# A change to a kernel

A Trainium2 kernel in raw Bass. Each change is traced through the code before it is run; then its result is given, and at the end why.

## The inputs

From the reference program:

~~~python
kernel_name = 'mk_conv_seq_d4_conv_nhwc128_f08b39'
~~~

The reference program's inputs, by name, type and shape:

~~~text
x: float32 [4, 64, 64, 128]
L0_conv_W1: float32 [3, 3, 128, 128]
L0_conv_b1: float32 [128]
L0_conv_W2: float32 [3, 3, 128, 256]
L0_conv_b2: float32 [256]
L0_conv_Wq: float32 [128, 4]
L0_conv_bq: float32 [4]
L0_conv_Wk: float32 [128, 4]
L0_conv_bk: float32 [4]
L0_conv_Wv: float32 [128, 16]
L0_conv_bv: float32 [16]
L0_conv_W3: float32 [128, 128]
L0_conv_b3: float32 [128]
L1_conv_gamma: float32 [1]
L2_conv_W_left: float32 [128, 128]
L2_conv_b_left: float32 [128]
L2_conv_W_right: float32 [128, 128]
L2_conv_b_right: float32 [128]
L2_conv_W_gate: float32 [128, 128]
L2_conv_b_gate: float32 [128]
L2_conv_W_eq: float32 [128, 128]
L2_conv_b_eq: float32 [128]
L2_conv_W_out: float32 [128, 128]
L2_conv_b_out: float32 [128]
L2_conv_ln_scale: float32 [128]
L2_conv_ln_bias: float32 [128]
L3_conv_gamma: float32 [1]
~~~

## The kernel

This version passes the check below. Parts that the changes do not touch are left out, as marked.

~~~python
import numpy as np
import concourse.bass as bass
from concourse import mybir
from contextlib import ExitStack
F32 = mybir.dt.float32
F32R = mybir.dt.float32r
BF16 = mybir.dt.bfloat16
ALU = mybir.AluOpType
ACT = mybir.ActivationFunctionType
AX = mybir.AxisListType
B, H, W, C = 4, 64, 64, 128
N = H * W
P = 128
DQK, DV, HEADS = 4, 16, 8
CHUNK = 512
CHUNKS = N // CHUNK
NG = B * CHUNKS
ROWS = CHUNK // W
TILES = CHUNK // P
TAPS = 9
STEPS = 3 * TAPS
HP, WP = H + 2, W + 2
IMG = HP * WP
NEG = -1e10
EPS_L = 1e-5
R = 2
GROUPS = 8
H2G = 4
NPOS = N // 2
# ... lines 30 to 36 stand in the diff
    return 0 <= g < NG
def lc(g):
    return g % CHUNKS
def pairs(g):
# ... lines 41 to 46 stand in the diff
    return range(n * (u - first) // (STEPS - first), n * (u - first + 1) // (STEPS - first))
def needs_below(g):
    return g + 1 if lc(g) < CHUNKS - 1 else g
MIRRORED = {(1, 0), (0, 2), (1, 2), (0, 3), (1, 3), (3, 2)}
KEPT = {(0, 1): 0, (2, 0): 1, (2, 1): 2, (3, 0): 3, (3, 1): 0, (2, 3): 0}
# ... lines 52 to 72 left out
PAIR = {item: 2 * (n % 2) for n, item in enumerate(ORDER)}
BEFORE = {item: ORDER[n - 2] if n >= 2 else None for n, item in enumerate(ORDER)}
def build_program(nc, x, W1, b1, W2, b2, Wq, bq, Wk, bk, Wv, bv, W3, b3, gamma1,
                  Wleft, bleft, Wright, bright, Wgate, bgate, Weq, beq, Wout, bout, ln_scale, ln_bias, gamma3, out):
    y0 = nc.dram_tensor("after_layer0", (B, H, W, C), F32, kind="Internal").ap()
    ctx = ExitStack()
    with ctx:
# ... lines 80 to 88 left out
        NB = 16
        bias = keep("bias", [P, NB])
        B1, B2A, B2B, QB, KB, BL, BG, BR, BO, G1, G3, BE, MQ, MQB, MK, MKB = range(NB)
        ln_s, ln_b = keep("ln_s", [P, C]), keep("ln_b", [P, C])
        zsum = keep("zsum", [P, 3, KT])
# ... lines 94 to 113 stand in the diff
            mpart = sa("mpart", [P, TILES, CHUNKS])
# ... lines 115 to 149 stand in the diff
        QTh, QTl = [t.rearrange("p (k i) -> p k i", i=2 * P) for t in (TH, TL)]
        Ph = pg[:, 0:2 * IHALF].rearrange("p (a n) -> p a n", a=2)
        Pl = pg[:, 2 * IHALF:4 * IHALF].rearrange("p (a n) -> p a n", a=2)
        Gh = pg[:, 0:2 * CHUNK].rearrange("p (a n) -> p a n", a=2)
        Gl = pg[:, 2 * CHUNK:4 * CHUNK].rearrange("p (a n) -> p a n", a=2)
        stash = res[:, 0:NPOS].rearrange("p (q n) -> p q n", n=CHUNK)
# ... lines 156 to 162 left out
        bA, bB, bC, bS, bT, bP = 0, 1, 2, 3, 5, 7
# ... lines 164 to 168 left out
        out_sent = sem("out_sent")
        xt_loaded = [sem(f"xt_loaded{i}") for i in range(2)]
# ... lines 171 to 178 left out
        S = {n: sem(n) for n in names_a + names_b}
        x_loaded = [sem(f"x_loaded{i}") for i in range(4)]
        xres_loaded = [sem(f"xres_loaded{i}") for i in range(4)]
        y0_stored = [sem(f"y0_stored{i}") for i in range(4)]
# ... lines 183 to 186 left out
        W3S = flat[:, TAPS * 2 * C + 6 * C:TAPS * 2 * C + 14 * C].rearrange("p (h o) -> p h o", o=C)
        weq = obuf[:, 3, 3, :]
        def image(plane, g):
            return plane[:, 1 + lc(g) * ROWS:1 + (lc(g) + 1) * ROWS, 1:1 + W]
        def rows(t):
            return t.rearrange("p (r w) -> p r w", w=W)
# ... lines 193 to 202 stand in the diff
            n = 0
            def load(dst, src):
                nonlocal n
                sp.dma_start(dst, src).then_inc(w_loaded, 16)
                n += 16
            def load_x(g):
                if g >= 4:
                    sp.wait_ge(S["x_transposed"], g - 3)
                sp.dma_start(xin[:, g % 4], pixels(x, g)).then_inc(x_loaded[g % 4], 16)
            def load_residual(g):
                if g >= 4:
                    sp.wait_ge(y0_stored[g % 4], 16 * (g // 4))
                else:
                    sp.wait_ge(dve_set, DVE_SET)
                sp.dma_start(obuf[:, g % 4], pixels(x, g)).then_inc(xres_loaded[g % 4], 16)
# ... lines 218 to 225 stand in the diff
            load(wqk[:, 0], Wq)
            load(wqk[:, 1], Wk)
            load(bqk[:, 0], bcast(bq, P, DQK))
            load(bqk[:, 1], bcast(bk, P, DQK))
            for q in range(4):
                load(W3S[q * G32:q * G32 + DV], W3.rearrange("(h d) o -> d h o", d=DV))
# ... lines 232 to 239 left out
            load(bias[:, B2A:B2A + 1], b2[0:C].rearrange("(c o) -> c o", o=1))
            load(bias[:, B2B:B2B + 1], b2[C:2 * C].rearrange("(c o) -> c o", o=1))
            load(bias[:, G1:G1 + 1], bcast(gamma1, P, 1))
            load(bias[:, G3:G3 + 1], bcast(gamma3, P, 1))
            load(bv_rep[:], bass.AP(tensor=bv.tensor, offset=bv.offset, ap=[[0, P], [0, TILES], [1, DV]]))
            load(b3_rep[:], bcast(b3, P, C))
# ... lines 246 to 254 stand in the diff
                    load_residual(s)
                if chunk_ok(s - 3):
# ... lines 257 to 270 stand in the diff
                    sp.wait_ge(S["x_pool"], 8 * b + 4 + g + 1)
                    sp.wait_ge(S["x_dve"], 8 * b + 4 + g + 1)
                    for r1 in range(R):
# ... lines 274 to 279 stand in the diff
        def _(pe):
            mm, tr = nc.tensor.matmul, nc.tensor.transpose
            def three(o, wh, wl, xh, xl, start, stop):
                mm(o, wh, xh, start=start, stop=False)
                mm(o, wh, xl, start=False, stop=False)
                return mm(o, wl, xh, start=False, stop=stop)
            def spread(o, v):
                for k in range(TILES):
                    last = tr(o[:, k * P:(k + 1) * P], v[:, k:k + 1].to_broadcast([P, P]), ident[:])
                return last
            def transpose_x(g):
                pe.wait_ge(x_loaded[g % 4], 16 * (g // 4 + 1))
                if g > 4:
                    pe.wait_ge(S["c1_ready"], g - 2)
                bank = xt_bank.get(g, bA)
                for t in range(TILES):
                    last = tr(psum[:, bank, t * P:(t + 1) * P], xin[:, g % 4, t, :], ident[:])
                last.then_inc(S["x_transposed"], 1)
            def conv1_tap(g, tap):
                bank = c1_bank.get(g, bA)
# ... lines 300 to 307 left out
                last = three(psum[:, bank, :], w1h[:, tap, :], w1l[:, tap, :],
# ... lines 309 to 311 left out
            def conv2_tap(g, tap, gate):
                bank = bB if gate else bC
# ... lines 314 to 324 left out
                last = three(psum[:, bank, :], w2h[:, tap, o:o + C], w2l[:, tap, o:o + C],
# ... lines 326 to 335 left out
            def project_values(g):
                if g >= 1:
                    pe.wait_ge(S["s_drained"], pairs_before(g))
                for t in range(TILES):
                    last = mm(psum[:, bS, t * G32:(t + 1) * G32], c3[:, t * P:(t + 1) * P], wv32[:], start=True, stop=True)
                last.then_inc(S["v_mm"], 1)
            def transpose_c3(g):
                pe.wait_ge(S["k_ready"], g + 1)
                for t in range(TILES):
                    last = tr(psum[:, bC, t * P:(t + 1) * P], c3[:, t * P:(t + 1) * P], ident[:])
                last.then_inc(S["ct_mm"], 1)
            def max_rows(g):
                pe.wait_ge(S["m_ready"], g + 1)
                pe.wait_ge(S["v_ready"], min(g + 2, NG))
                pe.wait_ge(S["s_drained"], pairs_before(g + 1))
                for t in range(TILES):
                    last = tr(psum[:, bS, t * P:(t + 1) * P], mstat[:, t, :], ident[:])
                last.then_inc(S["m_mm"], 1)
# ... lines 354 to 398 stand in the diff
                    pe.wait_ge(S["att_l"], g)
                e = pairs_before(g) + 2 * n
                pe.wait_ge(S["exp_done"], e + 2)
                key = g - lc(g) + n
                for q in range(4):
                    last = mm(psum[q * G32:(q + 1) * G32, bP, :], vaug[:, (key % VSLOTS) * TILES + q, :], prob[:, (e + q // 2) % 4, q % 2, :],
                              start=n == 0, stop=n == lc(g), tile_position=(0, q * G32))
                last.then_inc(S["pv_done"], 1)
            def attention_out(g):
                s = g + 3
                pe.wait_ge(S["att_l"], g + 1)
                if s < NG:
# ... lines 411 to 417 stand in the diff
                    ts_ = slice(t * P, (t + 1) * P)
                    mm(o, atth[:, ts_], mxh[:], start=True, stop=False)
                    mm(o, attl[:, ts_], mxh[:], start=False, stop=False)
# ... lines 421 to 433 stand in the diff
            for s in range(NG + 3):
                cm, ce, cy = s - 1, s - 2, s - 3
                for u in range(STEPS):
                    if u == 1 and chunk_ok(cy):
                        attend(cy, lc(cy))
                    if u == 2 and chunk_ok(ce):
                        max_rows(ce)
                    if u == 3 and s + 5 < NG:
# ... lines 442 to 466 stand in the diff
                    pe.wait_ge(S["p_ready"], 2 * KT * y + i + 1)
                elif kind == "qt":
                    pe.wait_ge(S["qtl_ready"], 8 * y + 2 * i + 2)
                elif kind == "rd":
                    pe.wait_ge(S["xn_ready"], 8 * (y + 1))
                elif kind == "z" and i == 0:
# ... lines 473 to 481 left out
            def positions(y, kk, bank):
                if y % 2 == 0:
                    pe.wait_ge(xt_loaded[y // 2 % 2], 32 * (y // 4 + 1))
                else:
                    pe.wait_ge(S["ln_ready"], GROUPS * (y // 2) + kk + 1)
                for k in range(2):
                    for r2 in range(R):
                        last = tr(psum[:, bank, (2 * k + r2) * P:(2 * k + r2 + 1) * P],
                                  xtv(y // 2)[:, r2, (2 * kk + k) * P:(2 * kk + k + 1) * P], ident[:])
                last.then_inc(S["qt_mm"], 1)
# ... lines 492 to 530 left out
            def energy(y, ih, j):
# ... lines 532 to 535 left out
                for q in range(2):
                    J, Q = j // TILES, 2 * ih + q
                    if (J, Q) in MIRRORED:
                        src_half, src_last = J // 2, TILES * Q + TILES - 1
                        pe.wait_ge(S["kept_done"], kept_before(y, src_half, src_last + 1))
                        for t in range(TILES):
                            last = tr(psum[:, pair + q, t * P:(t + 1) * P], store[KEPT[Q, J]][t][:, (j % TILES) * P:(j % TILES + 1) * P], ident[:])
                        continue
                    i0 = ih * IHALF + q * CHUNK
                    for r in range(R):
                        last = three(psum[:, pair + q, :], XNH[:, r, j * P:(j + 1) * P], XNL[:, r, j * P:(j + 1) * P],
                                     XNH[:, r, i0:i0 + CHUNK], XNL[:, r, i0:i0 + CHUNK], r == 0, r == 1)
                last.then_inc(S["e_mm"], 1)
            def apply(y, ih, j):
# ... lines 550 to 552 left out
                if j == 0 and ih == 0 and y % 2 == 1:
                    pe.wait_ge(S["z2_ready"], GROUPS * (y // 2 + 1))
                    pe.wait_ge(S["ot_ready"], GROUPS * (y // 2 + 1))
# ... lines 556 to 560 left out
                for r2 in range(R):
                    for q in range(2):
                        i0 = q * CHUNK
# ... lines 564 to 578 stand in the diff
                pair_transposed(y, 3)
                for s in range(GROUPS + 3):
                    if s < GROUPS:
                        p_ = slice(s * CHUNK, (s + 1) * CHUNK)
                        pair = pair_free(("lg", y, s))
                        pe.wait_ge(S["p_sum"], GROUPS * b + s + 1)
# ... lines 585 to 599 left out
                    if 0 <= f < GROUPS:
# ... lines 601 to 604 left out
                        for h in range(H2G):
                            last = tr(psum[:, 5, h * P:(h + 1) * P], oT[:, f % 2, h * P:(h + 1) * P], ident[:])
                        last.then_inc(S["ot_mm"], 1)
                    kk = s - 5
# ... lines 609 to 615 left out
        def _(act):
            a = nc.scalar.activation
            def elu_exp(g):
                act.wait_ge(S["elu_min"], g + 1)
                e = elu_at(g)
                a(e, e, ACT.Exp).then_inc(S["elu_exp"], 1)
            def elu_at(g):
                return {2: th[:, :], 3: ah[:, :], 4: c3[:, :]}.get(g, ebuf[:, g % 2, :]) if g < 5 else ebuf[:, g % 2, :]
            def elu_high(g):
                act.wait_ge(S["elu_read"], g + 1)
                a(image(xeh, g), rows(elu_at(g)), ACT.Copy).then_inc(S["xeh_ready"], 1)
            def c1_high(g):
                act.wait_ge(S["c1_mm"], g + 1)
                a(image(c1h, g), rows(psum[:, c1_bank.get(g, bA), :]), ACT.Identity, bias=bias[:, B1:B1 + 1]).then_inc(S["c1h_ready"], 1)
            def exp_pair(g, i):
                e = pairs_before(g) + i
# ... lines 632 to 645 stand in the diff
            a(sqh[:], sq[:, 0:5, :], ACT.Copy).then_inc(act_set, 1)
            a(mxh[:, 0:C], sq[:, 5, :], ACT.Copy).then_inc(act_set, 1)
            a(mxh[:, C:MC], densel[:], ACT.Copy).then_inc(act_set, 1)
# ... lines 649 to 651 left out
            for s in range(NG + 3):
                ce, cy = s - 2, s - 3
                for u in range(STEPS):
                    if u == 0 and s + 2 < NG:
                        c1_high(s + 2)
                    if u == 3 and chunk_ok(cy):
                        act.wait_ge(S["pv_done"], pairs_before(cy + 1) // 2)
                        if cy >= 1:
                            act.wait_ge(S["mh_mm"], cy)
                        a(atth[:], psum[:, bP, :], ACT.Copy).then_inc(S["att_h"], 1)
                    if u == 5 and s + 5 < NG:
# ... lines 663 to 670 stand in the diff
                            act.wait_ge(S["gate_mm"], s + 1)
                            if s == 0:
                                act.wait_ge(S["xe_ready"], 5)
                            a(th[:], psum[:, bB, :], ACT.Tanh, scale=0.5, bias=bias[:, B2B:B2B + 1]).then_inc(S["th_ready"], 1)
                        if u == 18:
                            act.wait_ge(S["value_mm"], s + 1)
                            a(ah[:], psum[:, bC, :], ACT.Identity, scale=0.5, bias=bias[:, B2A:B2A + 1]).then_inc(S["ah_ready"], 1)
# ... lines 678 to 680 left out
                        if u == 25:
                            act.wait_ge(S["qk_mm"], s + 1)
# ... lines 683 to 691 stand in the diff
                a(QTh[:, 2 * kk:2 * kk + 2, :], src, ACT.Copy).then_inc(S["qth_ready"], 1)
                for k in range(2):
                    n = 16 * y + 2 * kk + k
                    if n >= 4:
                        act.wait_ge(S["sq_ready"], n - 3)
                    a(square[:, n % 4], src[:, k], ACT.Square, accum_out=d2[:, 2 * kk + k:2 * kk + k + 1]).then_inc(S["sq_ready"], 1)
# ... lines 698 to 705 left out
            def spatial_layer(y):
                for ih in range(2):
                    for j in range(KT):
# ... lines 709 to 713 left out
                            act.wait_ge(S["kept_done"], kept_before(*tile_of(n - 1)))
# ... lines 715 to 735 left out
                        elif kind == "pt" and y % 2 == 0:
# ... lines 737 to 739 left out
                        for q in range(2):
                            a(stash[:, q], psum[:, 4 + q, :], ACT.Copy).then_inc(S["stash_act"], 1)
# ... lines 742 to 753 stand in the diff
                pair_high(y, 3)
                act.wait_ge(S["rs_mm"], b + 1)
                for r in range(R):
                    a(rs2[:, :, r], psum[:, 4, 0:H], ACT.Identity, scale=0.5, bias=bias[:, BR:BR + 1]).then_inc(S["rs_ready"], 1)
                for s in range(GROUPS + 3):
                    if s < GROUPS:
                        act.wait_ge(S["gt_mm"], GROUPS * b + s + 1)
# ... lines 761 to 775 left out
                    kk = s - 5
# ... lines 777 to 781 left out
        def _(dve):
            tt, ts, stt = nc.vector.tensor_tensor, nc.vector.tensor_scalar, nc.vector.scalar_tensor_tensor
            red = nc.vector.tensor_reduce
            def elu_at(g):
                return {2: th[:, :], 3: ah[:, :], 4: c3[:, :]}.get(g, ebuf[:, g % 2, :]) if g < 5 else ebuf[:, g % 2, :]
            def elu_min(g):
                dve.wait_ge(S["x_transposed"], g + 1)
                if g >= 5:
                    dve.wait_ge(S["xe_ready"], g - 1)
                ts(elu_at(g), psum[:, xt_bank.get(g, bA), :], 0.0, None, ALU.min).then_inc(S["elu_min"], 1)
            def elu(g):
                dve.wait_ge(S["elu_exp"], g + 1)
                e = elu_at(g)
                stt(e, e, -1.0, psum[:, xt_bank.get(g, bA), :], ALU.add, ALU.max).then_inc(S["elu_read"], 1)
            def c1_low(g):
# ... lines 797 to 808 stand in the diff
            dve.wait_ge(pool_set, POOL_SET)
            for w_, col, k in ((0, QB, 0.25), (1, KB, 1.0)):
                wide = sq[:, w_, :].rearrange("p (g c) -> p g c", c=G32)[:, :, 2:18].rearrange("p g (i d) -> p g i d", d=DQK)
                for i in range(4):
                    ts(wide[:, :, i, :], wqk[:, w_].unsqueeze(1).to_broadcast([P, 4, DQK]), k, None, ALU.mult).then_inc(dve_set, 1)
                sel = rowsel[:, :, 2:18].rearrange("p g (i d) -> p g i d", d=DQK)
                for g in range(4):
                    tt(seltmp[:, 4 * g:4 * g + 4, :], sel[:, g], bqk[:, w_].unsqueeze(1).to_broadcast([P, 4, DQK]), ALU.mult).then_inc(dve_set, 1)
# ... lines 817 to 841 left out
            for s in range(NG + 3):
                cm, ce, cy = s - 1, s - 2, s - 3
                for u in range(STEPS):
# ... lines 845 to 851 left out
                    if u == 4 and chunk_ok(cy):
                        dve.wait_ge(S["att_h"], cy + 1)
                        tt(attl[:], psum[:, bP, :], atth[:].bitcast(F32), ALU.subtract).then_inc(S["att_l"], 1)
                    if u == 5 and chunk_ok(cm):
                        dve.wait_ge(S["ct_mm"], cm + 1)
                        dve.wait_ge(S["xb_ready"], cm + 1)
                        o_ = obuf[:, cm % 4].rearrange("p t c -> p (t c)")
# ... lines 859 to 885 stand in the diff
                            dve.wait_ge(S["ah_ready"], s + 1)
                            if s >= 1:
# ... lines 888 to 891 left out
                            stt(c3[:], th[:], 1.0, ah[:], ALU.add, ALU.mult).then_inc(S["c3_ready"], 1)
                        if u == 26:
                            dve.wait_ge(S["tq_ready"], s + 1)
                            if s >= 3:
# ... lines 896 to 904 stand in the diff
                        dve.wait_ge(S["pv_done"], pairs_before(s - 2) // 2)
# ... lines 906 to 911 stand in the diff
                    dve.wait_ge(S["max_step"], 3 * cm + 1)
                    ts(mneg[:, 1, :], mneg[:, 0, :], -1.0, 1e9, ALU.mult, ALU.min).then_inc(S["max_step"], 1)
                    dve.wait_ge(S["max_step"], 3 * cm + 2)
                    nc.vector.tensor_copy(mnegh[:], mneg[:, 1, :]).then_inc(S["max_step"], 1)
                    dve.wait_ge(S["max_step"], 3 * cm + 3)
# ... lines 917 to 921 left out
            def positions_low(y, kk, bank):
                dve.wait_ge(S["qth_ready"], 8 * y + kk + 1)
                dve.wait_ge(S["sq_ready"], 16 * y + 2 * kk + 2)
                tt(QTl[:, 2 * kk:2 * kk + 2, :], psum[:, bank, :].rearrange("p (k i) -> p k i", k=2),
                   QTh[:, 2 * kk:2 * kk + 2, :].bitcast(F32), ALU.subtract).then_inc(S["qtl_ready"], 1)
# ... lines 927 to 946 left out
            def pair_low(y, i):
                for g in (2 * i, 2 * i + 1):
                    dve.wait_ge(S["pth_ready"], 4 * y + g + 1)
                    gs = slice(g * CHUNK, (g + 1) * CHUNK)
                    src = psum[:, PAIR[("pt", y, i)] + g % 2, :]
                    tt(TL[:, gs], src, TH[:, gs].bitcast(F32), ALU.subtract)
                    red(rpart[:, g, :], src.rearrange("p (h c r) -> p c h r", h=H2G, r=R), AX.XY, ALU.add).then_inc(S["p_sum"], 1)
            def spatial_layer(y, gcol):
# ... lines 955 to 987 left out
                for q in range(2, 4):
                    dve.wait_ge(S["zrow_copied"], 2 * y + q - 1)
                    for r2 in range(R):
                        tt(scaled[:, 2 * r2 + q - 2], psum[:, 4 + 2 * r2 + q - 2, :], zrow[:, q - 2], ALU.mult).then_inc(S["scaled_ready"], 1)
# ... lines 992 to 1004 stand in the diff
                pair_low(y, 3)
                dve.wait_ge(S["p_sum"], GROUPS * (b + 1))
                red(rsum[:], rpart[:, :, :].rearrange("p g c -> p c g"), AX.X, ALU.add).then_inc(S["rs_ready"], 1)
                rs_row = bcast_mid(rs2, H2G)
                dve.wait_ge(S["rs_ready"], 3 * b + 3)
                for s in range(GROUPS + 3):
# ... lines 1011 to 1022 left out
                    kk = s - 5
# ... lines 1024 to 1026 left out
                    if 0 <= f < GROUPS:
# ... lines 1028 to 1032 left out
                        for h in range(H2G):
                            ins = nc.vector.bn_stats(st[:, f % 2, h, :], z[:, h * C:(h + 1) * C])
# ... lines 1035 to 1038 left out
                        for h in range(H2G):
                            ins = nc.vector.bn_aggr(mv[:, f % 2, h, :], st[:, f % 2, h, :])
# ... lines 1041 to 1049 left out
        def _(gp):
# ... lines 1051 to 1112 left out
            def normalised_low(y, q0):
                for q in (q0, q0 + 1):
                    gp.wait_ge(S["xnh_ready"], 8 * y + 2 * q + 1)
                    xs = slice(q * CHUNK, (q + 1) * CHUNK)
                    tt(XNL[:, 0, xs], xn[:, 2 * q % 4], XNH[:, 0, xs].bitcast(F32), ALU.subtract).then_inc(S["xnl_pool"], 1)
            def spatial_layer(y):
                for ih in range(2):
                    for j in range(KT):
                        n = 2 * KT * y + KT * ih + j
# ... lines 1122 to 1127 stand in the diff
                            inverse_norm(y, 1)
                        if (ih, j) == (0, 5):
                            normalised_low(y, 2)
# ... lines 1131 to 1134 left out
                add_rows(y, 3)
            def add_rows(y, q):
                gp.wait_ge(S["scaled_ready"], 8 * y + 2 * q + 1)
# ... lines 1138 to 1145 stand in the diff
                inverse_norm(y, 0)
                normalised_low(y, 0)
                spatial_layer(y)
                for s in range(GROUPS + 4):
                    f = s - 1
                    if 0 <= f < GROUPS:
                        n = GROUPS * b + f
                        gp.wait_ge(S["gh_ready"], n + 1)
# ... lines 1154 to 1180 left out
OUT_SENT = 4 * R * 16
# ... lines 1182 to 1204 left out
~~~

## The check

Each version is built for the chip and then run in the instruction-level simulator with its race detector on. The run must end, and the outputs must be finite and agree with the reference within bounds. A version can fail by a data race, a semaphore race, a deadlock, NaN or inf, wrong values, a read of memory that it has not written, or a refusal by the build. The simulator fills memory that was never written with NaN and refuses most reads of bytes that still belong to an earlier tile.

## Change 1, to the kernel above

~~~diff
--- before.py
+++ after.py
@@ -30,7 +30,7 @@
 KT = NPOS // P
 IHALF = NPOS // 2
 G32 = 32
-KSLOTS = 5
+KSLOTS = 10
 VSLOTS = 10
 MC = C + 2
 def chunk_ok(g):
@@ -41,6 +41,12 @@
     return 2 * (lc(g) + 1)
 def pairs_before(g):
     return sum(pairs(i) for i in range(max(0, g)))
+def units(s):
+    return max([pairs(g) for g in (s - 1, s - 2) if chunk_ok(g)], default=0)
+def max_bank(g, i):
+    return 0 if g == NG - 1 and i % 2 else 3
+def exp_bank(g, i):
+    return 3 if g == NG - 1 and i % 2 else 5
 def share(n, u, first):
     if u < first:
         return range(0)
@@ -94,20 +100,31 @@
         with ExitStack() as one:
             def sa(name, shape, dt=F32):
                 return one.enter_context(nc.sbuf_tensor(name, shape, dt))
+            planes = sa("planes", [P, 4 * IMG + 8], F32R)
+            xeh, xel, c1h, c1l = [planes[:, i * IMG:(i + 1) * IMG].rearrange("p (r c) -> p r c", c=WP) for i in range(4)]
             w1h, w1l = sa("w1h", [P, TAPS, C], F32R), sa("w1l", [P, TAPS, C], F32R)
             w2h, w2l = sa("w2h", [P, TAPS, 2 * C], F32R), sa("w2l", [P, TAPS, 2 * C], F32R)
-            planes = sa("planes", [P, 4 * IMG + 8], F32R)
-            xeh, xel, c1h, c1l = [planes[:, i * IMG:(i + 1) * IMG].rearrange("p (r c) -> p r c", c=WP) for i in range(4)]
-            kop = sa("kop", [P, KSLOTS, CHUNK], F32R)
-            qop = sa("qop", [P, 3, CHUNK], F32R)
-            tq, tk = sa("tq", [P, CHUNK], F32R), sa("tk", [P, CHUNK], F32R)
-            vaug = sa("vaug", [P, VSLOTS * TILES, G32])
-            prob = sa("prob", [P, 4, 2, CHUNK])
             xin = sa("xin", [P, 4, TILES, C])
-            obuf = sa("obuf", [P, 4, TILES, C])
             ebuf = sa("ebuf_a", [P, 2, CHUNK])
             th, ah, c3 = sa("th", [P, CHUNK]), sa("ah", [P, CHUNK]), sa("c3", [P, CHUNK])
             c3h, c3l = sa("c3h", [P, CHUNK], F32R), sa("c3l", [P, CHUNK], F32R)
+            tq, tk = sa("tq", [P, CHUNK], F32R), sa("tk", [P, CHUNK], F32R)
+            identb = sa("identb", [P, P], BF16)
+            mask_q = sa("mask_q", [P, 2 * P], BF16)
+            mask_k = sa("mask_k", [P, CHUNK + 3 * P], BF16)
+            rowsel = sa("rowsel", [P, 4, G32])
+            seltmp = sa("seltmp", [P, 16, DQK])
+            wv32 = sa("wv32", [P, G32])
+            wqk = sa("wqk", [P, 2, DQK])
+            bqk = sa("bqk", [P, 2, DQK])
+            densel = sa("densel", [P, 2])
+            bv_rep = sa("bv_rep", [P, TILES, DV])
+            b3_rep = sa("b3_rep", [P, C])
+            kop = sa("kop", [P, KSLOTS, CHUNK], F32R)
+            qop = sa("qop", [P, 3, CHUNK], F32R)
+            vaug = sa("vaug", [P, VSLOTS * TILES, G32])
+            prob = sa("prob", [P, 4, 2, CHUNK])
+            obuf = sa("obuf", [P, 4, TILES, C])
             atth, attl = sa("atth", [P, CHUNK], F32R), sa("attl", [P, CHUNK], F32R)
             mxh, mxl = sa("mxh", [P, MC], F32R), sa("mxl", [P, MC], F32R)
             mstat = sa("mstat", [P, TILES, P])
@@ -115,35 +132,24 @@
             mneg = sa("mneg", [P, 2, TILES])
             mnegh = sa("mnegh", [P, TILES], F32R)
             rden = sa("rden_a", [P, TILES])
-            wv32 = sa("wv32", [P, G32])
-            identb = sa("identb", [P, P], BF16)
-            mask_q = sa("mask_q", [P, 2 * P], BF16)
-            mask_k = sa("mask_k", [P, CHUNK + 3 * P], BF16)
-            rowsel = sa("rowsel", [P, 4, G32])
-            seltmp = sa("seltmp", [P, 16, DQK])
-            wqk = sa("wqk", [P, 2, DQK])
-            bqk = sa("bqk", [P, 2, DQK])
-            densel = sa("densel", [P, 2])
-            bv_rep = sa("bv_rep", [P, TILES, DV])
-            b3_rep = sa("b3_rep", [P, C])
         with ExitStack() as two:
             def sb(name, shape, dt=F32):
                 return two.enter_context(nc.sbuf_tensor(name, shape, dt))
             XTb = [sb("xt_a", [P, N]), sb("xt_b", [P, N])]
+            t_planes = sb("t_planes", [P, 2 * N], F32R)
             xn_planes = sb("xn_planes", [P, 4 * NPOS], F32R)
-            t_planes = sb("t_planes", [P, 2 * N], F32R)
-            pg = sb("pg", [P, 4 * IHALF], F32R)
-            res = sb("res", [P, N])
-            kept = sb("kept", [P, 16, CHUNK])
             xn = sb("xn", [P, 4, CHUNK])
-            zrow = sb("zrow", [P, 2, CHUNK])
             square = sb("square", [P, 4, 2 * P])
-            rpart = sb("rpart", [P, GROUPS, H])
-            lgbuf = sb("lgbuf", [P, 4, CHUNK])
             d2, rd, gz = sb("d2", [P, KT]), sb("rd", [P, KT]), sb("gz", [P, KT])
             rsum = sb("rsum", [P, H])
             rs2 = sb("rs2", [P, H, 2])
             st, mv, rstd = sb("st", [P, 2, H2G, 6]), sb("mv", [P, 2, H2G, 2]), sb("rstd", [P, 2, H2G])
+            rpart = sb("rpart", [P, GROUPS, H])
+            pg = sb("pg", [P, 4 * IHALF], F32R)
+            res = sb("res", [P, N])
+            kept = sb("kept", [P, 16, CHUNK])
+            zrow = sb("zrow", [P, 2, CHUNK])
+            lgbuf = sb("lgbuf", [P, 4, CHUNK])
         psum = ctx.enter_context(nc.psum_tensor("psum", [P, 8, CHUNK], F32))
         XNH, XNL = [xn_planes[:, i * N:(i + 1) * N].rearrange("p (r n) -> p r n", r=R) for i in range(2)]
         TH, TL = [t_planes[:, i * N:(i + 1) * N] for i in range(2)]
@@ -193,10 +199,10 @@
         def pixels(t, g):
             b, c = divmod(g, CHUNKS)
             return t[b].rearrange("r w c -> (r w) c").rearrange("(k t p) c -> k p t c", t=TILES, p=P)[c]
-        def krows(g):
-            return 64 * (g % 2)
         def kslot(g):
-            return (g // 2) % KSLOTS
+            return g % KSLOTS
+        def first_bank(b):
+            return 3 if b == 0 else 4
         block = ctx.enter_context(nc.Block())
         @block.sync
         def _(sp):
@@ -218,8 +224,10 @@
             def store_chunk(g):
                 sp.wait_ge(S["o_ready"], g + 1)
                 sp.dma_start(pixels(y0, g), obuf[:, g % 4]).then_inc(y0_stored[g % 4], 16)
+            load_x(0)
+            load_x(1)
             sp.dma_start(stage1, W1.rearrange("a b i o -> i (a b) o")).then_inc(w1_loaded, 16)
-            for g in range(4):
+            for g in range(2, 5):
                 load_x(g)
             sp.dma_start(stage2, W2.rearrange("a b i o -> i (a b) o")).then_inc(w2_loaded, 16)
             sp.wait_ge(pool_set, POOL_CLEARED)
@@ -246,9 +254,17 @@
             load(ln_s[:], bcast(ln_scale, P, C))
             load(ln_b[:], bcast(ln_bias, P, C))
             assert n == W_LOADS, n
-            for g in range(4, 8):
+            for g in range(5, 8):
                 load_x(g)
+            def load_batch(b):
+                src = y0[b].rearrange("c (h r) k -> r c h k", r=R)
+                for r1 in range(R):
+                    sp.dma_start(XTb[b % 2][r1:P:R, :].rearrange("p (h k) -> p h k", k=C), src[r1]).then_inc(xt_loaded[b % 2], 16)
             for s in range(NG + 3):
+                if s == NG:
+                    sp.wait_ge(S["value_mm"], NG)
+                    load_batch(0)
+                    load_batch(1)
                 if s + 8 < NG:
                     load_x(s + 8)
                 if s < NG:
@@ -257,14 +273,6 @@
                     store_chunk(s - 3)
             for i in range(4):
                 sp.wait_ge(y0_stored[i], 16 * (NG // 4))
-            def load_batch(b):
-                if b >= 2:
-                    sp.wait_ge(out_sent, OUT_SENT * (b - 1))
-                src = y0[b].rearrange("c (h r) k -> r c h k", r=R)
-                for r1 in range(R):
-                    sp.dma_start(XTb[b % 2][r1:P:R, :].rearrange("p (h k) -> p h k", k=C), src[r1]).then_inc(xt_loaded[b % 2], 16)
-            load_batch(0)
-            load_batch(1)
             for b in range(B):
                 ob = out[b].rearrange("c (g h r) k -> g r c h k", r=R, h=8)
                 for g in range(4):
@@ -274,6 +282,7 @@
                         src = XTb[b % 2][r1:P:R, g * 8 * C:(g + 1) * 8 * C].rearrange("p (h k) -> p h k", k=C)
                         sp.dma_start(ob[g, r1], src).then_inc(out_sent, 16)
                 if b + 2 < B:
+                    sp.wait_ge(out_sent, OUT_SENT * (b + 1))
                     load_batch(b + 2)
             sp.wait_ge(out_sent, OUT_SENT * B)
         @block.tensor
@@ -354,45 +363,54 @@
             def score_pair(g, i):
                 tp, kc = divmod(i, lc(g) + 1)
                 key = g - lc(g) + kc
+                bank = max_bank(g, i)
+                diag = kc == lc(g)
+                width = 2 * (tp + 1) * P if diag else CHUNK
+                for a in range(2):
+                    t = 2 * tp + a
+                    rows_ = slice(a * G32, (a + 1) * G32)
+                    last = mm(psum[:, bank + a, 0:width], qop[rows_, g % 3, t * P:(t + 1) * P], kop[rows_, kslot(key), 0:width],
+                              start=not diag, stop=True, skip_group_check=diag)
+                last.then_inc(S["s_filled"], 1)
+            def score_free(g, i):
                 if i == 0:
                     pe.wait_ge(S["q_ready"], g + 1)
                     pe.wait_ge(S["k_ready"], g + 1)
                     pe.wait_ge(S["v_ready"], g + 1)
                     if g >= 1:
                         pe.wait_ge(S["mq_ready"], g)
+                elif g == NG - 1:
+                    if i >= 2:
+                        pe.wait_ge(S["s_drained"], pairs_before(g) + i - 1)
+                    else:
+                        pe.wait_ge(S["o_ready"], g - 2)
                 else:
                     pe.wait_ge(S["s_drained"], pairs_before(g) + i)
-                diag = kc == lc(g)
-                width = 2 * (tp + 1) * P if diag else CHUNK
-                k0 = krows(key)
-                if diag:
+                tp, kc = divmod(i, lc(g) + 1)
+                if kc == lc(g):
                     for a in range(2):
                         t = 2 * tp + a
-                        mm(psum[:, bS + a, t * P:width], identb[:], mask_q[:, 0:width - t * P], start=True, stop=False, skip_group_check=True)
-                for a in range(2):
-                    t = 2 * tp + a
-                    rows_ = slice(k0 + a * G32, k0 + (a + 1) * G32)
-                    last = mm(psum[:, bS + a, 0:width], qop[rows_, g % 3, t * P:(t + 1) * P], kop[rows_, kslot(key), 0:width],
-                              start=not diag, stop=True, skip_group_check=diag)
-                last.then_inc(S["s_filled"], 1)
-            def exp_pair(g, i):
+                        width = 2 * (tp + 1) * P
+                        mm(psum[:, max_bank(g, i) + a, t * P:width], identb[:], mask_q[:, 0:width - t * P], start=True, stop=False, skip_group_check=True)
+            def exp_free(g, i):
                 e = pairs_before(g) + i
                 if i == 0:
                     pe.wait_ge(S["mq_ready"], g + 1)
-                if e >= 1:
+                if g == NG - 1 and i >= 1:
+                    pe.wait_ge(S["exp_done"], e - 1)
+                elif e >= 1:
                     pe.wait_ge(S["exp_done"], e)
+                if i // 2 == lc(g):
+                    for a in range(2):
+                        o = (TILES - 1 - (2 * (i % 2) + a)) * P
+                        mm(psum[:, exp_bank(g, i) + a, :], identb[:], mask_k[:, o:o + CHUNK], start=True, stop=False)
+            def exp_pair(g, i):
                 kc, t0 = i // 2, 2 * (i % 2)
                 key = g - lc(g) + kc
-                k0 = krows(key)
-                diag = kc == lc(g)
-                if diag:
-                    for a in range(2):
-                        o = (TILES - 1 - (t0 + a)) * P
-                        mm(psum[:, bT + a, :], identb[:], mask_k[:, o:o + CHUNK], start=True, stop=False)
                 for a in range(2):
-                    rows_ = slice(k0 + a * G32, k0 + (a + 1) * G32)
-                    last = mm(psum[:, bT + a, :], kop[rows_, kslot(key), (t0 + a) * P:(t0 + a + 1) * P], qop[rows_, g % 3, :],
-                              start=not diag, stop=True)
+                    rows_ = slice((2 + a) * G32, (3 + a) * G32)
+                    last = mm(psum[:, exp_bank(g, i) + a, :], kop[rows_, kslot(key), (t0 + a) * P:(t0 + a + 1) * P], qop[rows_, g % 3, :],
+                              start=kc != lc(g), stop=True)
                 last.then_inc(S["t_filled"], 1)
             def attend(g, n):
                 if n == 0 and g >= 1:
@@ -411,7 +429,7 @@
                     pe.wait_ge(S["elu_read"], min(s + 6, NG))
                     pe.wait_ge(S["th_ready"], s + 1)
                 else:
-                    pe.wait_ge(S["q_ready"], NG)
+                    pe.wait_ge(S["s_drained"], pairs_before(NG))
                     pe.wait_ge(S["o_ready"], g)
                 for t in range(TILES):
                     o = psum[:, (bA, bB)[t // 2], (t % 2) * MC:(t % 2 + 1) * MC]
@@ -421,13 +439,15 @@
                     last = mm(o, atth[:, ts_], mxl[:], start=False, stop=True)
                 last.then_inc(S["mh_mm"], 1)
             pe.wait_ge(pool_set, POOL_IDENT)
-            for g in range(5):
+            for g in range(4):
                 transpose_x(g)
             pe.wait_ge(act_set, 1)
             pe.wait_ge(dve_set, 1)
             for g in range(3):
                 for tap in range(TAPS):
                     conv1_tap(g, tap)
+                if g == 0:
+                    transpose_x(4)
             pe.wait_ge(pool_set, POOL_SET)
             pe.wait_ge(act_set, ACT_SET)
             pe.wait_ge(dve_set, DVE_SET)
@@ -442,25 +462,31 @@
                         transpose_x(s + 5)
                     if u == 4 and chunk_ok(cm):
                         transpose_c3(cm)
-                    if u == 12 and chunk_ok(cy):
+                    if u == 12 and chunk_ok(cy) and s < NG:
                         attention_out(cy)
                     if s < NG:
                         if u < 2 * TAPS:
                             conv2_tap(s, u % TAPS, u < TAPS)
                         elif s + 3 < NG:
                             conv1_tap(s + 3, u - 2 * TAPS)
-                    if chunk_ok(cm):
-                        for i in share(pairs(cm), u, 3):
+                    for i in share(units(s), u, 4):
+                        score, exps = chunk_ok(cm) and i < pairs(cm), chunk_ok(ce) and i < pairs(ce)
+                        if score:
+                            score_free(cm, i)
+                        if exps:
+                            exp_free(ce, i)
+                        if score:
                             score_pair(cm, i)
-                    if chunk_ok(ce):
-                        for i in share(pairs(ce), u, 5):
-                            if i >= 3 and i % 2 == 1:
-                                attend(ce, (i - 3) // 2)
+                        if exps:
                             exp_pair(ce, i)
+                        if exps and i >= 3 and i % 2 == 1:
+                            attend(ce, (i - 3) // 2)
                     if u == 23 and s < NG:
                         project(s)
                 if s < NG:
                     project_values(s)
+                elif s < NG + 2:
+                    attention_out(cy)
             def pair_free(item):
                 kind, y, i = BEFORE[item] or (None, 0, 0)
                 if kind == "e":
@@ -564,15 +590,17 @@
                         last = three(psum[:, 4 + 2 * r2 + q, :], QTh[:, j, r2 * P:(r2 + 1) * P], QTl[:, j, r2 * P:(r2 + 1) * P],
                                      Ph[:, j % 2, i0:i0 + CHUNK], Pl[:, j % 2, i0:i0 + CHUNK], j == 0, j == KT - 1)
                 last.then_inc(S["ap_mm"], 1)
-            for i in range(4):
-                pe.wait_ge(y0_stored[i], 16 * (NG // 4))
             for b in range(B):
                 y = 2 * b
                 if b >= 1:
                     pe.wait_ge(S["scaled_ready"], 8 * y)
+                else:
+                    pe.wait_ge(S["exp_done"], pairs_before(NG))
                 for kk in range(4):
-                    positions(y, kk, 4 + kk)
-                pe.wait_ge(S["xn_ready"], 8 * y) if b >= 1 else None
+                    positions(y, kk, first_bank(b) + kk)
+                if b == 0:
+                    attention_out(NG - 1)
+                    pe.wait_ge(S["o_ready"], NG)
                 inverse_norms(y, 0, 4)
                 spatial_layer(y)
                 pair_transposed(y, 2)
@@ -632,14 +660,15 @@
                 act.wait_ge(S["t_filled"], e + 1)
                 if e >= 4:
                     act.wait_ge(S["pv_done"], (e - 4) // 2 + 1)
-                a(prob[:, e % 4], psum[:, bT:bT + 2, :], ACT.Exp).then_inc(S["exp_done"], 1)
+                a(prob[:, e % 4], psum[:, exp_bank(g, i):exp_bank(g, i) + 2, :], ACT.Exp).then_inc(S["exp_done"], 1)
             act.wait_ge(w1_loaded, 16)
             a(w1h[:], stage1, ACT.Copy).then_inc(act_set, 1)
             act.wait_ge(S["pads"], PADS)
-            for g in range(5):
-                elu_exp(g)
-            for g in range(5):
-                elu_high(g)
+            for g in range(6):
+                if g < 5:
+                    elu_exp(g)
+                if g >= 1:
+                    elu_high(g - 1)
             act.wait_ge(w2_loaded, 16)
             a(w2h[:], stage2, ACT.Copy).then_inc(act_set, 1)
             act.wait_ge(dve_set, DVE_FOLDED)
@@ -663,8 +692,8 @@
                         elu_exp(s + 5)
                     if u == 8 and s + 5 < NG:
                         elu_high(s + 5)
-                    if chunk_ok(ce):
-                        for i in share(pairs(ce), u, 5):
+                    for i in share(units(s), u, 4):
+                        if chunk_ok(ce) and i < pairs(ce):
                             exp_pair(ce, i)
                     if s < NG:
                         if u == 10:
@@ -683,9 +712,7 @@
                             if s >= 1:
                                 act.wait_ge(S["k_ready"], s)
                             a(tq[:], psum[:, bB, :], ACT.Identity, scale=bias[:, MQ:MQ + 1], bias=bias[:, MQB:MQB + 1]).then_inc(S["tq_ready"], 1)
-                            k0 = krows(s)
-                            a(tk[k0:k0 + 64, :], psum[k0:k0 + 64, bC, :], ACT.Identity, scale=bias[k0:k0 + 64, MK:MK + 1],
-                              bias=bias[k0:k0 + 64, MKB:MKB + 1]).then_inc(S["tk_ready"], 1)
+                            a(tk[:], psum[:, bC, :], ACT.Identity, scale=bias[:, MK:MK + 1], bias=bias[:, MKB:MKB + 1]).then_inc(S["tk_ready"], 1)
             def positions_high(y, kk, bank):
                 act.wait_ge(S["qt_mm"], 8 * y + kk + 1)
                 src = psum[:, bank, :].rearrange("p (k i) -> p k i", k=2)
@@ -742,12 +769,10 @@
                 for q in range(2):
                     act.wait_ge(S["zrow_mm"], 4 * y + q + 3)
                     a(zrow[:, q], psum[:, PAIR[("z", y, 1)] + q, :], ACT.Copy).then_inc(S["zrow_copied"], 1)
-            for i in range(4):
-                act.wait_ge(y0_stored[i], 16 * (NG // 4))
             for b in range(B):
                 y = 2 * b
                 for kk in range(4):
-                    positions_high(y, kk, 4 + kk)
+                    positions_high(y, kk, first_bank(b) + kk)
                 normalised_high(y, 0)
                 spatial_layer(y)
                 pair_high(y, 2)
@@ -797,12 +822,33 @@
                 dve.wait_ge(S["c1h_ready"], g + 1)
                 stt(image(c1l, g), rows(psum[:, c1_bank.get(g, bA), :]), bias[:, B1:B1 + 1], image(c1h, g).bitcast(F32),
                     ALU.add, ALU.subtract).then_inc(S["c1_ready"], 1)
+            def pixels_out(g):
+                dve.wait_ge(S["mh_mm"], g + 1)
+                mh = psum[:, bA:bA + 2, 0:2 * MC].rearrange("p a (t c) -> p a t c", c=MC)
+                rd4 = rden[:, :].rearrange("p (a t) -> p a t", a=2)
+                ts(rd4, mh[:, :, :, C], 1e-10, None, ALU.add).then_inc(S["den_step"], 1)
+                dve.wait_ge(S["den_step"], 2 * g + 1)
+                nc.vector.reciprocal(rden[:], rden[:]).then_inc(S["den_step"], 1)
+                dve.wait_ge(S["den_step"], 2 * g + 2)
+                dve.wait_ge(S["ct_done"], g + 1)
+                for t in range(TILES):
+                    ins = stt(obuf[:, g % 4, t, :], mh[:, t // 2, t % 2, 0:C], rden[:, t:t + 1], obuf[:, g % 4, t, :], ALU.mult, ALU.add)
+                ins.then_inc(S["o_ready"], 1)
+            def max_pair(g, i):
+                tp, kc = divmod(i, lc(g) + 1)
+                width = 2 * (tp + 1) * P if kc == lc(g) else CHUNK
+                dve.wait_ge(S["s_filled"], pairs_before(g) + i + 1)
+                if i == 0 and g >= 1:
+                    dve.wait_ge(S["max_step"], 3 * g)
+                bank = max_bank(g, i)
+                red(mpart[:, 2 * tp:2 * tp + 2, kc], psum[:, bank:bank + 2, 0:width], AX.X, ALU.max).then_inc(S["s_drained"], 1)
             dve.wait_ge(act_set, 1)
             tt(w1l[:], stage1, w1h[:].bitcast(F32), ALU.subtract).then_inc(dve_set, 1)
-            for g in range(5):
-                elu_min(g)
-            for g in range(5):
-                elu(g)
+            for g in range(6):
+                if g < 5:
+                    elu_min(g)
+                if g >= 1:
+                    elu(g - 1)
             dve.wait_ge(act_set, 2)
             tt(w2l[:], stage2, w2h[:].bitcast(F32), ALU.subtract).then_inc(dve_set, 1)
             dve.wait_ge(w_loaded, W_LOADS)
@@ -859,27 +905,11 @@
                         tt(o_, psum[:, bC, :], o_, ALU.add).then_inc(S["ct_done"], 1)
                     if u == 7 and s + 5 < NG:
                         elu(s + 5)
-                    if u == 13 and chunk_ok(cy):
-                        dve.wait_ge(S["mh_mm"], cy + 1)
-                        mh = psum[:, bA:bA + 2, 0:2 * MC].rearrange("p a (t c) -> p a t c", c=MC)
-                        rd4 = rden[:, :].rearrange("p (a t) -> p a t", a=2)
-                        ts(rd4, mh[:, :, :, C], 1e-10, None, ALU.add).then_inc(S["den_step"], 1)
-                        dve.wait_ge(S["den_step"], 2 * cy + 1)
-                        nc.vector.reciprocal(rden[:], rden[:]).then_inc(S["den_step"], 1)
-                        dve.wait_ge(S["den_step"], 2 * cy + 2)
-                        dve.wait_ge(S["ct_done"], cy + 1)
-                        for t in range(TILES):
-                            ins = stt(obuf[:, cy % 4, t, :], mh[:, t // 2, t % 2, 0:C], rden[:, t:t + 1], obuf[:, cy % 4, t, :], ALU.mult, ALU.add)
-                        ins.then_inc(S["o_ready"], 1)
-                    if chunk_ok(cm):
-                        for i in share(pairs(cm), u, 3):
-                            tp, kc = divmod(i, lc(cm) + 1)
-                            width = 2 * (tp + 1) * P if kc == lc(cm) else CHUNK
-                            n = pairs_before(cm) + i
-                            dve.wait_ge(S["s_filled"], n + 1)
-                            if i == 0 and cm >= 1:
-                                dve.wait_ge(S["max_step"], 3 * cm)
-                            red(mpart[:, 2 * tp:2 * tp + 2, kc], psum[:, bS:bS + 2, 0:width], AX.X, ALU.max).then_inc(S["s_drained"], 1)
+                    if u == 13 and chunk_ok(cy) and s < NG:
+                        pixels_out(cy)
+                    for i in share(units(s), u, 4):
+                        if chunk_ok(cm) and i < pairs(cm):
+                            max_pair(cm, i)
                     if s < NG:
                         if u == 19:
                             dve.wait_ge(S["th_ready"], s + 1)
@@ -896,9 +926,7 @@
                                 dve.wait_ge(S["t_filled"], pairs_before(s - 2))
                             stt(qop[:, s % 3, :], psum[:, bB, :], bias[:, QB:QB + 1], tq[:].bitcast(F32), ALU.add, ALU.subtract).then_inc(S["q_ready"], 1)
                             dve.wait_ge(S["tk_ready"], s + 1)
-                            k0 = krows(s)
-                            stt(kop[k0:k0 + 64, kslot(s), :], psum[k0:k0 + 64, bC, :], bias[k0:k0 + 64, KB:KB + 1], tk[k0:k0 + 64, :].bitcast(F32),
-                                ALU.add, ALU.subtract).then_inc(S["k_ready"], 1)
+                            stt(kop[:, kslot(s), :], psum[:, bC, :], bias[:, KB:KB + 1], tk[:].bitcast(F32), ALU.add, ALU.subtract).then_inc(S["k_ready"], 1)
                 if s < NG:
                     dve.wait_ge(S["v_mm"], s + 1)
                     if s >= 3:
@@ -906,6 +934,8 @@
                     src = psum[:, bS, 0:TILES * G32].rearrange("p (t d) -> p t d", d=G32)[:, :, 0:DV]
                     v0 = (s % VSLOTS) * TILES
                     tt(vaug[:, v0:v0 + TILES, 0:DV], src, bv_rep[:], ALU.add).then_inc(S["v_ready"], 1)
+                if chunk_ok(cy) and s >= NG:
+                    pixels_out(cy)
                 if chunk_ok(cm):
                     dve.wait_ge(S["s_drained"], pairs_before(cm + 1))
                     red(mneg[:, 0, :], mpart[:, :, 0:lc(cm) + 1], AX.X, ALU.max).then_inc(S["max_step"], 1)
@@ -992,13 +1022,11 @@
                     dve.wait_ge(S["scaled_ready"], 8 * y + 2 * q + 2)
                     xv = XTv[:, 1, q * CHUNK:(q + 1) * CHUNK]
                     tt(xv, scaled[:, q], xv, ALU.add).then_inc(S["x_dve"], 1)
-            for i in range(4):
-                dve.wait_ge(y0_stored[i], 16 * (NG // 4))
             for b in range(B):
                 y = 2 * b
                 XT = XTb[b % 2]
                 for kk in range(4):
-                    positions_low(y, kk, 4 + kk)
+                    positions_low(y, kk, first_bank(b) + kk)
                 normalise(y, 0, 4)
                 spatial_layer(y, G1)
                 pair_low(y, 2)
@@ -1122,6 +1150,9 @@
                         for q in range(2):
                             if (j // TILES, 2 * ih + q) in KEPT:
                                 gp.wait_ge(S["p_ready"], n + 1)
+                                if n == 0:
+                                    for i in range(4):
+                                        gp.wait_ge(y0_stored[i], 16 * (NG // 4))
                                 nc.gpsimd.tensor_copy(store[KEPT[j // TILES, 2 * ih + q]][j % TILES],
                                                       pexp[:, j % 2, q * CHUNK:(q + 1) * CHUNK]).then_inc(S["kept_done"], 1)
                         if (ih, j) == (0, 3):
@@ -1138,8 +1169,6 @@
                 t = stash[:, q] if q < 2 else scaled[:, q - 2]
                 xv = xtv(y // 2)[:, 0, q * CHUNK:(q + 1) * CHUNK]
                 tt(xv, t, xv, ALU.add).then_inc(S["x_pool"], 1)
-            for i in range(4):
-                gp.wait_ge(y0_stored[i], 16 * (NG // 4))
             for b in range(B):
                 y = 2 * b
                 XT = XTb[b % 2]
~~~

### Trace

1. The hunks, in order.
- KSLOTS goes from 5 to 10; `units`, `max_bank` and `exp_bank` are new.
- Both SBUF stacks are reordered.
- `krows` goes, `kslot` becomes `g % KSLOTS`, `first_bank` appears.
- SP: `load_x` order, and `load_batch(0)` and `(1)` move to `s == NG`.
- PE: scores use rows 0-63, exps rows 64-127; the waits are split into `score_free` and `exp_free`; `attend` follows `exp_pair`; late `attention_out` calls move; `transpose_x(4)` follows conv1 of chunk 0.
- ACT and DVE: startup loops interleave, `tk` and `kop` use all partitions, `pixels_out` and `max_pair` are functions.
- The `y0_stored` waits go from PE, ACT and DVE; GpSimd keeps one before its first `kept` copy.

2. Space. Stage one grows by 5*2048 = 10240 bytes. Its list sums to about 191,992 bytes and stage two to 191,712, so the peak rises by about 280 bytes. The `keep` tensors are partly left out; the growth is small.

3. Are all 128 rows of `kop` meaningful? The old code used `k0` 0 or 64 by key parity, against whichever `qop` chunk, so every 32-row group of `psum[:, bC]`, `bias` and `qop` already carried data. The setup writes `wide` for four groups for both operands. The full-height `tk` and `kop` instructions therefore compute the same rows, both halves for each key. `project` is left out, but no printed line makes it write half.

4. Slot reuse. Writing `kop` for s=20 takes slot 0, last held by key 10. Chunk 18 (ce) uses keys 16 to 18, and key 10's last user is chunk 15. DVE waits `t_filled` at `pairs_before(s - 2)`, covering exps through chunk s-3. At the worst position, ce=s-2 with lc 7 reaches key s-9, a different slot. That wait closes it.

5. Attend order. With n=0, i=3: `exp_free` waits exp_done at pb+3. ACT's exp pb+2 needs pv_done at (pb+2-4)//2+1 = pb/2, which is the previous chunk's last attend, issued at u=1. For general n, exp pb+2n+2 needs pb/2+n, issued at i=2n+1. No cycle results. `attend(g, 0)` also needs att_l, which DVE issues at u=4 ahead of `max_pair`, fed by ACT at u=3.

6. Does splitting mask from score break accumulation? For a diagonal, tp=0, a=1: the mask starts columns 128-255 and clears the bank's bits; the score over 0-255 then adds on 128-255 and overwrites 0-127. Only matmuls into other banks come between. The Trainium skill's PSUM page says one `first_mm` clears only its own bank, so both groups stand. Within one `s`, score row tiles and exp row tiles write different banks, so they do not access the same bank at the same time, which the tiling warning on that page forbids.

7. Last chunk, g=31, scores at s=32. i=0 uses banks 3,4 after q, k, v and mq of chunk 30. i=1 uses banks 0,1: it waits o_ready at 29, so `pixels_out(28)` has read them, and q_ready 32 at i=0 frees bank 1 from the projection. i=2 waits s_drained at pb+1, pair 0; i=15 waits pb+14, pair 13, same bank. At s=33 exp i=1 takes banks 3,4: `max_rows(31)` waited for all s_drained, and mq_ready 32 at i=0 frees the statistics. i=2 waits exp_done e-1, which is pair 0. The banks hold.

8. Tail deadlock? At the end of s=32, `attention_out(29)` waits all s_drained, which DVE produced within the u loop, and o_ready 29. DVE then does `pixels_out(29)`, before `max_step` for chunk 31. s=33 repeats for 30, with o_ready 30. ACT's att_h for 31 waits mh_mm 31, issued at the end of s=33. At s=34 PE attends 31, runs `positions`, then `attention_out(31)`; DVE's att_l at u=4 does not depend on positions. Then o_ready reaches 32 and DVE proceeds to `positions_low`. SP's `load_batch` precedes `store_chunk(29)`, so xt_loaded is not held up.

9. Early batch loads. XTb covers bytes 0-32768, inside xeh and xel (0-34848). value_mm 32 follows every conv1 on PE, and PE starts and completes matmuls in order. The y0 source, batches 0 and 1, is chunks 0-15; `load_residual(28..31)` made SP wait y0_stored at 112 per slot, so chunks 0-27 are stored. `load_batch(b + 2)` still waits `OUT_SENT * (b + 1)`.

10. Stage-two writes without y0_stored. QTh and QTl sit at 32768-65536 over xel's tail, c1h and c1l, finished by conv2. xn_planes covers w1, w2 and part of xin. xn, square and d2 cover xin, ebuf and th, all consumed ahead of PE's qt_mm. pg and res cover c3, masks, tq and kop: exp_done for all pairs and o_ready 32 precede energies. Obuf lies at about 176,440-184,630 and is still read by the last store DMA. It meets kept's tail, zrow and the head of lgbuf.

11. Who orders those? The Pool copy to kept waits y0_stored. ACT waits `kept_done` inside the spatial layer, and zrow and the pair-layer lgbuf come later. The placement of `pexp` is left out; were it in lgbuf, its first write would precede the wait and touch slot 3. The new order puts res before kept, zrow and lgbuf, roughly by first use. This stays a residual risk, unprovable from printed lines.

12. PSUM at the handover. Positions use banks 3-6 after exp_done of everything; bank 7 is untouched until `attention_out(31)` has waited att_l. Bank 3 is next written by a pair item in banks 2,3. Energies need normalised data, and DVE issues `normalise` after all four `positions_low`, so bank 3 has been read; the first ORDER item is left out, but n=0 goes to banks 0,1, freed by o_ready 32. The removed `xn_ready` 8*y wait for b>=1 is covered by scaled_ready 8*y, later in DVE's order.

13. Startup. conv1(0) needs chunks 0 and 1: ACT's order exp0, exp1, high0, exp2, high1 and DVE's min0, min1, elu0, min2, elu1 need only transposes 0-2. min4 waits for `transpose_x(4)`, after conv1(0); elu3, needed by conv1(2), follows it. `load_x(4)` waits x_transposed 1. No cycle. `xt_bank` and `c1_bank` are left out.

14. Weighing: no printed line yields a fault. The riskiest new access is the early XT load over the conv planes, closed by `sp.wait_ge(S["value_mm"], NG)`; next is obuf's overlap, closed by Pool's moved y0_stored wait if `pexp` lies outside lgbuf. The forecast is a pass, with a data race as the main alternative.

Verdict before the run: it passes the check (chance of passing: 77 in 100).

### Result

The version passed the check. It also gave the right result on a Trainium2 chip.

## Why change 1 passed

A near version failed with a data race:

~~~text
RaceCondition: Single-core race (core 0)
WRITE(kept) without proper synchronization with prior op READ(obuf) that updates y0_stored1 to 128, but this WRITE only waited on y0_stored1 >= 112. The prior op is SDMA packets on HWDGE queue of SP (qSPDynamicHW) engines 0,1,2,3,4,5,6,7,8,9,10,11,12,13,14,15 (#127 on engine 0).
Prior Instruction I-271 :  SP DMACopy wait:S[o_ready]>=30 out=[dt.float32@after_layer0_set+1900544:[[128, 128], [16384, 4], [1, 128]]] in=[dt.float32@obuf_set+512:[[2048, 128], [128, 4], [1, 128]]] queue=qSPDynamicHW mode=Copy oob_is_err=True cce_op=AluOpType.bypass single_packet=False ant_dge_precooked=True  update:S[y0_stored1]+=16
[cut]
~~~

From that version to this one:

~~~diff
--- before.py
+++ after.py
@@ -1151,4 +1151,7 @@
                             if (j // TILES, 2 * ih + q) in KEPT:
                                 gp.wait_ge(S["p_ready"], n + 1)
+                                if n == 0:
+                                    for i in range(4):
+                                        gp.wait_ge(y0_stored[i], 16 * (NG // 4))
                                 nc.gpsimd.tensor_copy(store[KEPT[j // TILES, 2 * ih + q]][j % TILES],
                                                       pexp[:, j % 2, q * CHUNK:(q + 1) * CHUNK]).then_inc(S["kept_done"], 1)
~~~

The easiest break is at the handover, where stage-two tensors reuse bytes that the last stores of `obuf` still read. Added up unpadded from the printed shapes, `obuf` spans bytes 176,424 to 184,616 and `kept` spans 146,656 to 179,424, so the tail of `kept` covers slot 0 and part of slot 1.

The change drops the handover waits on `y0_stored` from PE, ACT and DVE. It puts Pool's wait before the first copy: `if n == 0:` then `gp.wait_ge(y0_stored[i], 16 * (NG // 4))`, which is 128. The pair (0, 1) is in `KEPT`, so the wait runs at y=0, ih=0, j=0, before any write of `kept`.

The near version lacks only these lines. Its message names a write of `kept` against the store reading `obuf_set+512`, slot 1. That store raises `y0_stored1` to 128, while the writer had waited only for 112, the value that `load_residual` reaches for the last chunk of each slot.

The deciding rule is the DMA page's: only the full semaphore count says that a transfer is done. The message applies it to this pair. `zrow` and the head of `lgbuf` overlap `obuf` too; ACT's `kept_done` wait likely carries the order to them. The near version on a chip: not run.

The trace in hindsight. Step 10 placed `obuf` under the tail of `kept`, and step 11 closed it with "The Pool copy to kept waits y0_stored"; that pair is the one in the near version's message. Step 14 ranked the early XT load above it, with `obuf` second.



Step 3 rested on the unseen `project`, step 11 on the place of `pexp`, step 12 on the first item of `ORDER`, and step 13 on `xt_bank` and `c1_bank`. The pass settles these doubts for the simulator: no race was reported on `lgbuf` and `kop` gave right values. The chip run shows only a right result.

To carry over. When a change moves a phase's completion waits later or removes them, overlay the two phases' buffers in bytes, and check that the first write over a buffer a store DMA still reads follows a wait for that store's full semaphore count.
